# A change to a kernel

A Trainium2 kernel in raw Bass. Each change is traced through the code before it is run; then its result is given, and at the end why.

## The inputs

From the reference program:

~~~python
kernel_name = 'mk_xattn_seq_d4_seqx_r8_c7eb1f'
~~~

The reference program's inputs, by name, type and shape:

~~~text
x: float32 [4, 256, 256]
ctx_2048: float32 [4, 256, 256]
mask_BxS2_ik0: int32 [4, 256]
mask_1x1xSxS2_fc1: float32 [1, 1, 256, 256]
mask_Bx1xSxS2_ff1: float32 [4, 1, 256, 256]
mask_Bx1xSxS2_ff0: float32 [4, 1, 256, 256]
L0_xattn_q_w: float32 [256, 256]
L0_xattn_q_b: float32 [256]
L0_xattn_kv_w: float32 [256, 512]
L0_xattn_kv_b: float32 [512]
L0_xattn_out_w: float32 [256, 256]
L0_xattn_out_b: float32 [256]
L0_xattn_postnorm_w: float32 [256]
L0_xattn_mlp_w1: float32 [256, 1024]
L0_xattn_mlp_b1: float32 [1024]
L0_xattn_mlp_w2: float32 [1024, 256]
L0_xattn_mlp_b2: float32 [256]
L1_xattn_ln1_scale: float32 [256]
L1_xattn_ln1_offset: float32 [256]
L1_xattn_wq1: float32 [256, 2048]
L1_xattn_bq1: float32 [2048]
L1_xattn_wk1: float32 [256, 2048]
L1_xattn_bk1: float32 [2048]
L1_xattn_wv1: float32 [256, 2048]
L1_xattn_bv1: float32 [2048]
L1_xattn_wo1: float32 [2048, 256]
L1_xattn_bo1: float32 [256]
L1_xattn_bias_k1: float32 [1, 1, 16, 128]
L1_xattn_bias_v1: float32 [1, 1, 16, 128]
L1_xattn_ln2_scale: float32 [256]
L1_xattn_ln2_offset: float32 [256]
L1_xattn_wq2: float32 [256, 2048]
L1_xattn_bq2: float32 [2048]
L1_xattn_wk2: float32 [256, 2048]
L1_xattn_bk2: float32 [2048]
L1_xattn_wv2: float32 [256, 2048]
L1_xattn_bv2: float32 [2048]
L1_xattn_wo2: float32 [2048, 256]
L1_xattn_bo2: float32 [256]
L1_xattn_bias_k2: float32 [1, 1, 16, 128]
L1_xattn_bias_v2: float32 [1, 1, 16, 128]
L1_xattn_ln_mlp_scale: float32 [256]
L1_xattn_ln_mlp_offset: float32 [256]
L1_xattn_w_fc1: float32 [256, 1024]
L1_xattn_b_fc1: float32 [1024]
L1_xattn_w_fc2: float32 [1024, 256]
L1_xattn_b_fc2: float32 [256]
L2_xattn_ln1_s: float32 [256]
L2_xattn_ln1_b: float32 [256]
L2_xattn_w_qkv: float32 [256, 768]
L2_xattn_b_qkv: float32 [768]
L2_xattn_w_ao: float32 [256, 256]
L2_xattn_b_ao: float32 [256]
L2_xattn_ln2_s: float32 [256]
L2_xattn_ln2_b: float32 [256]
L2_xattn_w_q: float32 [256, 256]
L2_xattn_b_q: float32 [256]
L2_xattn_w_kv: float32 [256, 512]
L2_xattn_b_kv: float32 [512]
L2_xattn_w_co: float32 [256, 256]
L2_xattn_b_co: float32 [256]
L2_xattn_ln3_s: float32 [256]
L2_xattn_ln3_b: float32 [256]
L2_xattn_w1: float32 [256, 1024]
L2_xattn_b1: float32 [1024]
L2_xattn_w2: float32 [1024, 256]
L2_xattn_b2: float32 [256]
L3_xattn_Wq: float32 [256, 256]
L3_xattn_bq: float32 [256]
L3_xattn_Wk: float32 [256, 64]
L3_xattn_bk: float32 [64]
L3_xattn_Wv: float32 [256, 64]
L3_xattn_bv: float32 [64]
L3_xattn_Wo: float32 [256, 256]
L3_xattn_bo: float32 [256]
L3_xattn_gamma: float32 [256]
L3_xattn_beta: float32 [256]
~~~

## The kernel

This version passes the check below. Parts that the changes do not touch are left out, as marked.

~~~python
from contextlib import ExitStack
import concourse.bass as bass
from concourse import mybir
ALU = mybir.AluOpType
ACT = mybir.ActivationFunctionType
AX = mybir.AxisListType
F32 = mybir.dt.float32
I32 = mybir.dt.int32
P = 128
B = 4
T = 256
D = 256
KT = D // P
QT = T // P
F = 4 * D
FT = F // P
QUAD = 4
# ... lines 18 to 22 left out
NORM_AT = 5
STARTED = ["m_gelu", "m_out", "m_y", "b_kq", "b_v", "b_exp", "b_tout", "b_oout", "b_yout"]
# ... lines 25 to 29 left out
COLS = ["q0", "k0", "b10", "post", "ln1s", "ln1o", "ln2s", "ln2o", "lnms", "lnmo", "b11",
        "l2s1", "l2b1", "q2", "k2", "l2s2", "l2b2", "q2c", "k2c", "l2s3", "l2b3", "b12", "q3", "k3",
        "bq1", "bk1", "key1", "bq2", "bk2", "key2"]
WIDTHS = dict.fromkeys(COLS, KT) | dict.fromkeys(["b10", "b11", "b12"], FT) | {"k3": 1} | dict.fromkeys(
    ["bq1", "bk1", "key1", "bq2", "bk2", "key2"], G1 * H1)
ROWS = ["v0", "o0", "m0", "o1", "o2", "m1", "v2", "o2s", "v2c", "o2c", "m2", "v3", "o3", "gamma", "beta"]
# ... lines 36 to 40 left out
    def at(self, name, turn, k=0):
        return turn * self.per[name] + (self.base[name] + k)
    def since(self, name, turn, k):
        return self.at(name, turn, max(k, 0))
class Part:
    def __init__(self, name, b, vrow, orow, w, self_kv, before, norm):
        self.name, self.b, self.vrow, self.orow, self.w, self.self_kv = name, b, vrow, orow, w, self_kv
        self.before, self.norm = before, norm
        self.qcol, self.kcol = "q" + name, "k" + name
class Small:
    def __init__(self, name, parts, kv=KT, res=2, kinds="mult", scale=1.0, turn_lag=4, copy_lag=4,
                 vector_copies=(), host=None):
        self.name, self.parts, self.kv, self.res, self.kinds, self.scale = name, parts, kv, res, kinds, scale
# ... lines 54 to 58 left out
        self.units = QUAD * self.vqs
        self.count = len(parts) * self.units
# ... lines 61 to 64 left out
    def unit(self, u):
        p, n = divmod(u, self.units)
        i, n = divmod(n, QUAD * self.tile_vqs)
        half, n = divmod(n, QUAD * self.res)
        return p, i, half, n // QUAD, n % QUAD
    def pv_slot(self, vq):
        return QUAD * vq + 10
# ... lines 72 to 77 left out
    def after(self, slot):
        return slot - 1 if self.kinds == "mult" else slot | (QUAD - 1)
    def invert_slot(self, tile):
        return (tile + 1) * self.units // 2 + (1 if self.kinds == "mult" else 3)
    def last_slot(self):
        return self.norm_slot(len(self.parts) - 1) | (QUAD - 1)
    def loads(self):
        return ["q"] + [f"k{i}" for i in range(2 if self.kv == 4 else 1)] + [f"v{i}" for i in range(self.kv // 2)]
    def projected(self, slot):
        p, s = divmod(slot, self.units)
        at = [3, 6, 13] if self.kinds == "mult" else [2, 6, 14] if len(self.loads()) == 3 else [2, 6, 14, 22, 26]
# ... lines 89 to 92 left out
    def _bank_uses(self):
        out = [(n, 0) for n in self.loads()]
        for slot in range(self.last_slot() + 1):
# ... lines 96 to 105 left out
    def before(self, m):
        same = [x for x in range(m) if self.bank_of(x) == self.bank_of(m)]
        return self.uses[same[-1]] if same else None
    def evacuated(self, what, p):
        by_scalar = what[0] == "k"
        mine = sum(w != "n" and (w[0] == "k") == by_scalar for w, _ in self.uses[:self.use(what, p) + 1])
        return ("a_kout" if by_scalar else "a_pout"), mine
# ... lines 113 to 117 left out
SMALL = [
    Small("0", [Part("0", b, "v0", "o0", 0, False, None, "l0") for b in range(B)], kv=4, kinds="add", scale=1.0 / 16,
          vector_copies=(0, 4)),
    Small("2", [Part("2", b, "v2", "o2s", 1, True, "l21", "l22") for b in range(B)]
          + [Part("2c", b, "v2c", "o2c", 0, False, "l22", "l23") for b in range(B)],
          scale=0.25, turn_lag=5, copy_lag=3, host="l21"),
    Small("3", [Part("3", b, "v3", "o3", 1, False, "l3t", "l3") for b in range(B)], res=4, kinds="add",
          scale=8.0 ** -0.5, vector_copies=(0, 3, 6), host="l3t"),
]
NORMS = dict(
    l0=("rms", 1e-6, "post", None, "v"), l11=("ln", 1e-5, "ln1s", "ln1o", "s"), l12=("ln", 1e-5, "ln2s", "ln2o", "s"),
    l1m=("ln", 1e-5, "lnms", "lnmo", "s"), l21=("ln", 1e-5, "l2s1", "l2b1", "s"),
    l22=("ln", 1e-5, "l2s2", "l2b2", "s"), l23=("ln", 1e-5, "l2s3", "l2b3", "s"), l3t=("raw", 0.0, None, None, "s"),
    l3=("last", 1e-6, None, None, None))
ADDED = [("a0", 0), ("a0", 1), ("a0", 2), ("m0", 0), ("a0", 3), ("m0", 1), ("m0", 2), ("m0", 3)] + [
    (n, b) for n in ("b11", "b12", "m1", "a2") for b in range(B)] + [
    ("a2c", b) for b in range(B)] + [("m2", b) for b in range(B)] + [("a3", b) for b in range(B)]
def build(nc, a):
    ctx = ExitStack()
    with ctx:
# ... lines 138 to 140 left out
        def sem(name):
            if name not in sems:
                sems[name] = ctx.enter_context(nc.semaphore(name))
            return sems[name]
# ... lines 145 to 158 left out
        w_m2 = sb("w_m2", [P, FT, D])
# ... lines 160 to 213 left out
        def small_stage(c):
            units, tiles, copies = c.count, c.tiles, sum(c.by_vector(u) for u in range(c.count))
            uses = [w for w, _ in c.uses if w != "n"]
            return stage(1, dict(
                a_maskin0=0 if c.name == "0" else 32, a_maskin1=0 if c.name == "0" else 32, a_mask=5 if c.name == "2" else B,
                a_proj=len(uses), a_kout=sum(w[0] == "k" for w in uses), a_pout=sum(w[0] != "k" for w in uses), a_scores=units,
                a_masked=units if c.kinds == "mult" else 0, a_max=units, a_exp=units, a_t=units,
                a_tout=units - copies, a_toutv=copies, a_pv=units // QUAD, a_inv=tiles, a_recip=tiles, a_rt=tiles,
# ... lines 222 to 228 left out
        def mlp_stage():
            return stage(B, dict(m_h=FT, m_gelu=FT, m_y=1, m_out=1))
# ... lines 231 to 236 left out
        S = {}
# ... lines 238 to 241 left out
        S["m1"] = mlp_stage()
        S["a2"] = small_stage(SMALL[1])
        S["m2"] = mlp_stage()
        S["a3"] = small_stage(SMALL[2])
        for name in NORMS:
            S[name] = norm_stage(name)
        def end(st, name, turns=1):
            return S[st].base[name] + turns * S[st].per[name]
        def added(eng, st, b):
            eng.wait_ge(sem("r_add"), ADDED.index((st, b)) + 1)
        def rows_turned(eng, name, b):
            s = "l_h" + NORMS[name][4]
            eng.wait_ge(sem(s), S[name].at(s, 0, b + 1))
        block = ctx.enter_context(nc.Block())
        @block.sync
        def _(sp):
# ... lines 258 to 278 left out
            def group_weights(j, g):
                bs, side = S[f"b1{j}"], g % 2
                before, n = (bs, g - 1) if g >= 2 else (S["b11"], G1 - 1 + g) if j == 2 else (None, 0)
                if before:
                    sp.wait_ge(sem("b_kqp"), before.at("b_kqp", 0, n * HEADS // G1))
                    sp.wait_ge(sem("b_vp"), before.at("b_vp", 0, n * 2 * B))
                load(g_qkv[side][:, :, :, :], a[f"g{j}"][g], f"c_qkv{side}")
                if before:
                    sp.wait_ge(sem("b_v"), before.at("b_v", 0, n * 2 * B))
                load(g_bv[:, side, :], a[f"gbv{j}"][g].to_broadcast([P, H1 * P]), f"c_bv{side}")
                if before:
                    sp.wait_ge(sem("b_yh"), before.at("b_yh", 0, n * HEADS // G1))
                    sp.wait_ge(sem("c_key"), before.at("c_key", 0, n))
                load(g_o[side][:, :, :], a[f"go{j}"][g], f"c_o{side}")
                load(g_key_v[:, side, :, :], a[f"gkey{j}"][g], f"c_o{side}")
            def mask_load(st, what, b, count):
                side = (b + 1) % 2
                sp.wait_ge(sem("a_max"), count)
# ... lines 297 to 299 left out
            sp.wait_ge(sem("a_scores"), end("a0", "a_scores"))
            group_weights(1, 1)
            sp.wait_ge(sem("m_y"), end("m0", "m_y", B))
# ... lines 303 to 305 left out
            sp.wait_ge(sem("a_yout"), end("a0", "a_yout"))
# ... lines 307 to 309 left out
            a2, a3, n2, n3 = S["a2"], S["a3"], SMALL[1].units, SMALL[2].units
            mask_load(a2, "2c", 0, end("a0", "a_max"))
            for j, g in ((1, 2), (1, 3), (2, 0), (2, 1), (2, 2), (2, 3)):
                group_weights(j, g)
            sp.wait_ge(sem("m_y"), end("m1", "m_y", B))
            mlp_weights(2)
            mask_load(a2, "2c", 1, a2.at("a_max", 0, 4 * n2))
            sp.wait_ge(sem("a_yout"), a2.at("a_yout", 0, 4))
            load(w_qkv[1][:, :, :, :], a["w_3"], "s_w1")
            load(w_o[1][:, :, :], a["wo_3"], "s_w1")
            mask_load(a2, "2c", 2, a2.at("a_max", 0, 5 * n2))
            mask_load(a2, "2c", 3, a2.at("a_max", 0, 6 * n2))
            mask_load(a3, "3", 0, a2.at("a_max", 0, 7 * n2))
            mask_load(a3, "3", 1, a2.at("a_max", 0, 8 * n2))
            mask_load(a3, "3", 2, a3.at("a_max", 0, n3))
            mask_load(a3, "3", 3, a3.at("a_max", 0, 2 * n3))
# ... lines 326 to 328 left out
            sp.wait_ge(sem("l_store"), end("l3", "l_store"))
        @block.tensor
        def _(pe):
            mm = nc.tensor.matmul
            def turn_rows(name, b, out):
                if NORMS[name][0] == "raw":
                    pe.wait_ge(sem("m_out"), S["m2"].at("m_out", b, 1))
# ... lines 336 to 343 left out
            def attention(c):
                st = S["a" + c.name]
                def keys(p, k, t):
                    x = c.parts[p]
                    src = hT if x.self_kv or t >= QT else ctxT
                    return src[:, x.b, k, t % QT * P:(t % QT + 1) * P]
                def free(use):
                    was = c.before(use)
                    if was and was[0] == "n":
                        name, b = (c.host, B - 1) if was[1] < 0 else (c.parts[was[1]].norm, c.parts[was[1]].b)
                        rows_turned(pe, name, b)
                    elif was:
                        name, count = c.evacuated(*was)
                        pe.wait_ge(sem(name), st.at(name, 0, count))
                def project(what, p, n):
                    x = c.parts[p]
                    w, b = w_qkv[x.w], x.b
                    m = c.use(what, p)
                    out = bank[c.bank_of(m)]
                    if n == 0:
                        free(m)
                        if what == "q" and x.before:
                            rows_turned(pe, x.before, b)
                        if what == "q" and c.name == "0" and b == 1:
                            pe.wait_ge(sem("s_rest"), 32)
                        if what == "q" and x.name == "2c" and b == 0:
                            pe.wait_ge(sem("s_w0"), 32)
                    if what == "q":
                        for k in range(KT):
                            last = mm(out[:, n * T:(n + 1) * T], w[:, 0, k, n * P:(n + 1) * P],
                                      hT[:, b, k, :], start=(k == 0), stop=(k == KT - 1))
                    elif what[0] == "k":
                        if c.name == "0" and b == 0:
                            pe.wait_ge(sem("s_ctx"), 16)
                        i = int(what[1]) if c.kv == 4 else n
                        src = [ctxT, hT][n] if c.kv == 4 else hT if x.self_kv else ctxT
                        if i < c.ktiles:
                            for k in range(KT):
                                last = mm(out[:, n * T:(n + 1) * T], w[:, 1, k, i * P:(i + 1) * P],
                                          src[:, b, k, :], start=(k == 0), stop=(k == KT - 1))
                            if i == c.ktiles - 1 and c.kv != 4:
                                last.then_inc(sem("a_proj"), 1)
                    else:
                        for k in range(KT):
                            last = mm(out[:, n * T:n * T + c.vw], keys(p, k, 2 * int(what[1]) + n),
                                      w[:, 2, k, 0:c.vw], start=(k == 0), stop=(k == KT - 1))
                    if n == 1 and (what[0] != "k" or c.kv == 4):
                        last.then_inc(sem("a_proj"), 1)
                def scores(first):
                    free = "a_masked" if c.kinds == "mult" else "a_max"
                    if first >= QUAD:
                        pe.wait_ge(sem(free), st.at(free, 0, first))
                    for part in range(QT // c.halves):
                        for u in range(first, first + QUAD):
# ... lines 398 to 400 left out
                            out = bank[u % QUAD][:, part * T:(part + 1) * T] if c.halves == 1 else bank[u % QUAD][:, :]
# ... lines 402 to 405 left out
                def transposes(u):
                    pe.wait_ge(sem("a_exp"), st.at("a_exp", 0, u + 1))
                    if u >= 2:
                        name, count = c.copied(u - 2)
                        pe.wait_ge(sem(name), st.at(name, 0, count))
# ... lines 411 to 416 left out
                def times_v(vq):
                    for u in range(QUAD * vq, QUAD * (vq + 1)):
                        name, count = c.copied(u)
                        if u == QUAD * vq + 3 or c.by_vector(u) != c.by_vector(u + 1):
                            pe.wait_ge(sem(name), st.at(name, 0, count))
# ... lines 422 to 426 left out
                    for t in range(c.kv):
                        for u in range(QUAD * vq, QUAD * (vq + 1)):
# ... lines 429 to 453 left out
                        last.then_inc(sem("a_proj"), 1)
                def slot(s):
                    if s < c.count and s % QUAD == 0:
                        if s % c.units == 0:
                            p, n = s // c.units, [w for w in c.loads() if w[0] == "k"][-1]
                            pe.wait_ge(sem("a_kout"), st.at("a_kout", 0, c.evacuated(n, p)[1]))
                            pe.wait_ge(sem("a_pout"), st.at("a_pout", 0, c.evacuated("q", p)[1]))
                        scores(s)
                    if s == c.turn_lag:
                        pe.wait_ge(sem("a_pout"), st.at("a_pout", 0, c.evacuated(c.loads()[-1], 0)[1]))
                        if c.name == "0":
                            pe.wait_ge(sem("s_const"), 64)
                        else:
                            pe.wait_ge(sem("m_out"), end("m1" if c.name == "2" else "m2", "m_out", B))
                    for p in c.normed(s):
                        free(c.use("n", p))
                        name, b = (c.host, B - 1) if p < 0 else (c.parts[p].norm, c.parts[p].b)
                        turn_rows(name, b, bank[7])
                    for vq in range(c.count // QUAD):
                        if c.pv_slot(vq) == s:
                            times_v(vq)
                    if 0 <= s - c.turn_lag < c.count:
                        transposes(s - c.turn_lag)
                    for tile in range(c.tiles):
                        if c.tile_slot(tile) == s:
                            reciprocals(tile)
                    for p in range(len(c.parts)):
                        for q in range(QT):
                            if c.y_slot(p) + q == s:
                                outputs(p, q)
                    for n in range(2):
                        for what, p in c.projected(s - n) if s >= n else []:
                            project(what, p, n)
                if c.name == "0":
                    for what in c.loads():
# ... lines 489 to 495 stand in the diff
                    for f in range(FT + 2):
                        if b == 0 and after:
                            for s in {1: [2, 3], 2: [4, 5, 6], 4: [7, 8, 9, 10, 11],
                                      8: range(12, c.last_slot() - c.count + 1)}.get(f, []):
                                after(c.count + s)
                        elif b == 0 and f == 8:
                            turn_rows(before, B - 1, bank[7])
                        elif b >= 1 and f == NORM_AT:
                            if b == 1:
# ... lines 505 to 510 stand in the diff
                                if n == 1:
                                    pe.wait_ge(sem("b_oout"), end("b12", "b_oout"))
                                else:
                                    pe.wait_ge(sem("a_oout"), end("a2", "a_oout"))
# ... lines 515 to 528 stand in the diff
                            pe.wait_ge(sem("m_gelu"), st.since("m_gelu", b, f - 3))
                            if b == 0 and f == 2 and n == 1:
                                pe.wait_ge(sem("b_yout"), end("b12", "b_yout"))
                            if b == 0 and f == 0 and n != 1:
                                pe.wait_ge(sem("a_max"), end("a" + c.name, "a_max"))
                            for k in range(KT):
                                last = mm(bank[f % 4][:, 0:T], w_m1[:, k, f * P:(f + 1) * P],
                                          hT[:, b, k, :], start=(k == 0), stop=(k == KT - 1))
                            last.then_inc(sem("m_h"), 1)
                        if f >= 2:
                            if f == 2:
                                pe.wait_ge(sem("m_out"), st.at("m_out", b))
                                if b == 0 and n != 1:
                                    for name in ("a_tout", "a_toutv"):
                                        pe.wait_ge(sem(name), end("a" + c.name, name))
                            pe.wait_ge(sem("m_gelu"), st.at("m_gelu", b, f - 1))
                            for q in range(QT):
                                last = mm(bank[4 + q][:, 0:D], h1T[:, f - 2, q * P:(q + 1) * P],
                                          w_m2[:, f - 2, :], start=(f == 2), stop=(f == FT + 1))
                    last.then_inc(sem("m_y"), 1)
            def wide(j, before, own):
                st = S[f"b1{j}"]
                def weights(name, g, count):
                    pe.wait_ge(sem(f"{name}{g % 2}"), st.at(f"{name}{g % 2}", 0, count * (g // 2 + 1)))
                def kq(n):
                    u, h = divmod(n, H1)
                    g, b = divmod(u, B)
                    out = bank[KQ_BANK]
                    if n % (B * H1) == 0:
                        weights("c_qkv", g, 16)
                    if g == 0 and h == 0:
                        rows_turned(pe, before, b)
                    pe.wait_ge(sem("b_kq"), st.at("b_kq", 0, n))
                    for k in range(KT):
                        mm(out[:, 0:T], g_qkv[g % 2][:, 1, k, h * P:(h + 1) * P], ctxT[:, b, k, :],
                           start=(k == 0), stop=(k == KT - 1))
# ... lines 565 to 601 left out
                def project(n):
                    u, h = divmod(n, H1)
                    g, b = divmod(u, B)
                    if n % (B * H1) == 0:
                        weights("c_o", g, 32)
                    if h == 0:
                        pe.wait_ge(sem("b_yout"), st.at("b_yout", 0, u))
                    pe.wait_ge(sem("b_oout"), st.at("b_oout", 0, n + 1))
                    with_key = h == H1 - 1 and g == G1 - 1
                    for q in range(QT):
                        last = mm(bank[Y_BANK[q]][:, 0:D], oT1[:, n % H1, q * P:(q + 1) * P], g_o[g % 2][:, h, :],
                                  start=(h == 0), stop=(h == H1 - 1 and not with_key))
                    if with_key:
                        pe.wait_ge(sem("d_tout"), st.at("d_tout", 0, b + 1))
                        pe.wait_ge(sem("c_keyout"), st.at("c_keyout", 0, G1))
                        for q in range(QT):
                            last = mm(bank[Y_BANK[q]][:, 0:D], p_keyT[:, b, q * P:(q + 1) * P], key_out[:, :],
                                      start=False, stop=True)
                    last.then_inc(sem("b_yh"), 1)
# ... lines 621 to 634 left out
                if j == 1:
                    pe.wait_ge(sem("m_gelu"), end("m0", "m_gelu", B))
                else:
                    rows_turned(pe, before, B - 2)
# ... lines 639 to 644 left out
                if j == 1:
                    pe.wait_ge(sem("m_out"), end("m0", "m_out", B))
                for n in range(HEADS):
# ... lines 648 to 651 left out
                    if n == 0:
                        pe.wait_ge(sem("b_v"), st.at("b_v", 0, 2))
                        turn_rows(before, B - 1, bank[V_BANK])
# ... lines 655 to 658 left out
                    if h == 0 and u > UNITS - B:
                        b = u - (UNITS - B) - 1
                        if u == UNITS - B + 1:
                            pe.wait_ge(sem("b_v"), st.at("b_v", 0, 2 * u + 2))
                        else:
                            rows_turned(pe, own, b - 1)
                        learned_weights(b)
                    times_v(n)
                    if h in (1, 2) and u + 1 < UNITS:
                        if h == 1 and u == 0:
                            rows_turned(pe, before, B - 1)
                        if h == 1 and u in (2, 6, 10, 12):
                            pe.wait_ge(sem("c_keyout"), st.at("c_keyout", 0, [2, 6, 10, 12].index(u) + 1))
                        if h == 1 and u > UNITS - B:
                            pe.wait_ge(sem("d_tout"), st.at("d_tout", 0, u - (UNITS - B)))
                        values(u + 1, h - 1)
                    if n >= 1:
                        project(n - 1)
                    if h == H1 - 1 and u > UNITS - B:
                        if u + 1 < UNITS:
                            pe.wait_ge(sem("b_v"), st.at("b_v", 0, 2 * u + 4))
                        else:
                            pe.wait_ge(sem("d_tout"), st.at("d_tout", 0, B - 1))
                        turn_rows(own, u - (UNITS - B) - 1, bank[V_BANK])
                rows_turned(pe, own, B - 2)
                learned_weights(B - 1)
                project(HEADS - 1)
            pe.wait_ge(sem("s_first"), 80)
            c = SMALL[0]
            slot, _ = attention(c)
            for s in range(c.count + 2):
                slot(s)
            mlp(0, "l0", "l11", slot, c)
            wide(1, "l11", "l12")
            wide(2, "l12", "l1m")
            pe.wait_ge(sem("d_tout"), end("b12", "d_tout"))
# ... lines 695 to 711 stand in the diff
            def take_rows(name, b, src):
                kind, eps, scale, offset, by = NORMS[name]
                act.wait_ge(sem("l_t"), S[name].at("l_t", 0, b + 1))
                for k in range(KT):
                    last = nc.scalar.activation(hT[:, b, k, :], src[:, k * T:(k + 1) * T], ACT.Identity,
                                                bias=col(offset, k) if offset else 0.0,
                                                scale=col(scale, k) if scale else 1.0)
                last.then_inc(sem("l_hs"), 1)
            def keys_of(c):
                st = S["a" + c.name]
                def keys(what, p):
                    m = c.use(what, p)
                    act.wait_ge(sem("a_proj"), st.at("a_proj", 0, c.proj(what, p)))
                    if p >= 2:
                        act.wait_ge(sem("a_scores"), st.at("a_scores", 0, (p - 1) * c.units))
                    src, bias = bank[c.bank_of(m)], c.parts[p].kcol
                    if c.kv == 4:
                        i = int(what[1])
                        last = nc.scalar.activation(kT[:, p % 2, i, :], src[:, :], ACT.Identity, bias=col(bias, i))
                    else:
                        for i in range(c.ktiles):
                            last = nc.scalar.activation(kT[:, p % 2, i, 0:T], src[:, i * T:(i + 1) * T], ACT.Identity,
                                                        bias=col(bias, i))
                    last.then_inc(sem("a_kout"), 1)
                return keys
            def attention(c):
                st, keys = S["a" + c.name], keys_of(c)
                def exps(u):
                    p, i, half, r, j = c.unit(u)
                    tile = 2 * p + i
                    act.wait_ge(sem("a_max"), st.at("a_max", 0, u + 1))
                    if tile >= 2 and u % (c.units // 2) == 0:
                        act.wait_ge(sem("a_inv"), st.at("a_inv", 0, tile - 1))
                    for q in ([half] if c.halves == 2 else range(QT)):
                        s = probs[:, u % PROBS, :] if c.halves == 2 else probs[:, u % PROBS, q * T:(q + 1) * T]
                        k = 0 if c.halves == 2 else q
                        last = nc.scalar.activation(s, s, ACT.Exp, bias=negmax[:, u % PROBS, k:k + 1], scale=-1.0,
                                                    accum_out=sums[:, tile % 2, q, j * c.res + r:j * c.res + r + 1])
                    last.then_inc(sem("a_exp"), 1)
                def turned(u):
                    act.wait_ge(sem("a_t"), st.at("a_t", 0, u + 1))
                    if u >= TURNED:
                        act.wait_ge(sem("a_pv"), st.at("a_pv", 0, (u - TURNED) // QUAD + 1))
                    nc.scalar.activation(pT[:, u % TURNED, :], bank[4 + u % 2][:, :], ACT.Copy).then_inc(sem("a_tout"), 1)
                if c.name == "0":
                    for what in c.loads():
                        if what[0] == "k":
                            keys(what, 0)
                for slot in range(c.count + c.copy_lag):
                    if slot >= c.copy_lag and not c.by_vector(slot - c.copy_lag):
                        turned(slot - c.copy_lag)
                    if slot < c.count:
                        exps(slot)
                    ahead = slot - 1 + c.turn_lag - c.copy_lag
                    for p in [p for x in range(ahead if slot else 0, ahead + 1) for p in c.normed(x)]:
                        name, b = (c.host, B - 1) if p < 0 else (c.parts[p].norm, c.parts[p].b)
                        if NORMS[name][4] == "s":
                            take_rows(name, b, bank[7])
                    for what, p in c.projected(ahead) if ahead >= 0 else []:
                        if what[0] == "k":
                            keys(what, p)
            def mlp(n, gelu, before, own, keys=None):
                st = S[f"m{n}"]
                for b in range(B):
                    act.wait_ge(sem("m_y"), st.at("m_y", b))
                    for f in range(FT):
# ... lines 778 to 789 stand in the diff
                def kq(n):
                    u, h = divmod(n, H1)
                    at = u // B * H1 + h
                    act.wait_ge(sem("b_kqp"), st.at("b_kqp", 0, n + 1))
                    if n >= 2:
                        act.wait_ge(sem("b_scores"), st.at("b_scores", 0, 2 * (n - 1)))
                    src = bank[KQ_BANK]
                    nc.scalar.activation(kT1[:, n % 2, 0:T], src[:, 0:T], ACT.Identity, bias=col(f"bk{j}", at))
                    nc.scalar.activation(kT1[:, n % 2, T:K1], col(f"key{j}", at), ACT.Copy)
                    nc.scalar.activation(qT1[:, n % 2, :], src[:, T:2 * T], ACT.Identity, bias=col(f"bq{j}", at))\
                        .then_inc(sem("b_kq"), 1)
                def exps(n):
                    act.wait_ge(sem("b_negmax"), st.at("b_negmax", 0, n + 1))
                    if n >= 2:
                        act.wait_ge(sem("b_t"), st.at("b_t", 0, n - 1))
                    for q in range(QT):
                        last = nc.scalar.activation(probs1[:, n % 2, q, :], bank[q][:, 0:K1], ACT.Exp,
                                                    bias=stats1[:, n % 2, 1, q:q + 1], scale=scale,
                                                    accum_out=stats1[:, n % 2, 2, q:q + 1])
                    last.then_inc(sem("b_exp"), 1)
                def turned(n):
                    act.wait_ge(sem("b_t"), st.at("b_t", 0, n + 1))
                    if n >= 2:
                        act.wait_ge(sem("b_pv"), st.at("b_pv", 0, n - 1))
                    nc.scalar.activation(pT1[:, n % 2, :, :].rearrange("p t q -> p (t q)"), bank[T_BANK][:, :],
                                         ACT.Copy).then_inc(sem("b_tout"), 1)
                def learned_weights(b):
                    act.wait_ge(sem("d_t"), st.at("d_t", 0, b + 1))
                    nc.scalar.activation(p_keyT[:, b, :], bank[V_BANK][0:G1 * H1, 0:T], ACT.Copy).then_inc(sem("d_tout"), 1)
                kq(0)
                exps(0)
                kq(1)
                for n in range(HEADS):
                    u, h = divmod(n, H1)
                    turned(n)
                    if n + 1 < HEADS:
                        exps(n + 1)
                    if n == 0:
                        take_rows(before, B - 1, bank[V_BANK])
# ... lines 829 to 832 left out
                    if h == H1 - 1 and u > UNITS - B:
                        take_rows(own, u - (UNITS - B) - 1, bank[V_BANK])
# ... lines 835 to 837 left out
            mlp(0, ACT.Gelu_apprx_tanh, "l0", "l11")
            wide(1, "l11", "l12")
            wide(2, "l12", "l1m")
            mlp(1, ACT.Gelu, "l1m", "l21", keys_of(SMALL[1]))
            attention(SMALL[1])
            mlp(2, ACT.Gelu_apprx_tanh, "l23", "l3t", keys_of(SMALL[2]))
# ... lines 844 to 847 left out
        def _(dve):
            v = nc.vector
            def row_stats(name, b, src):
# ... lines 851 to 863 left out
                if kind == "rms":
                    v.tensor_tensor(ms[:, at], mv[:, at, 0], mv[:, at, 0], ALU.mult).then_inc(sem("l_ms"), 1)
# ... lines 866 to 870 left out
            def norm_rows(name, b, src):
# ... lines 872 to 875 left out
                if kind == "last":
                    for q in range(b * QT, (b + 1) * QT):
                        last = v.scalar_tensor_tensor(z[:, q, :], src[:, q, :], mv[:, q, 0:1], row("gamma"),
                                                      ALU.subtract, ALU.mult)
# ... lines 880 to 883 left out
                for q in range(b * QT, (b + 1) * QT):
                    if kind == "rms":
                        last = v.tensor_scalar(z[:, q, :], src[:, q, :], rstd[:, q:q + 1], None, ALU.mult)
                    elif kind == "ln":
                        last = v.tensor_scalar(z[:, q, :], src[:, q, :], mv[:, q, 0:1], rstd[:, q:q + 1],
                                               ALU.subtract, ALU.mult)
                    else:
                        last = v.scalar_tensor_tensor(z[:, q, :], z[:, q, :], rstd[:, q:q + 1], row("beta"),
                                                      ALU.mult, ALU.add)
                last.then_inc(sem("l_out" if kind == "last" else "l_z"), 1)
            def take_rows(name, b, src):
                kind, eps, scale, offset, by = NORMS[name]
                dve.wait_ge(sem("l_t"), S[name].at("l_t", 0, b + 1))
                for k in range(KT):
                    last = v.tensor_scalar(hT[:, b, k, :], src[:, k * T:(k + 1) * T], col(scale, k), None, ALU.mult)
                last.then_inc(sem("l_hv"), 1)
            def projections_of(c):
                st = S["a" + c.name]
                def queries(p):
# ... lines 903 to 907 left out
                    for i in range(KT):
                        for r in range(c.res):
                            last = v.tensor_scalar(q_res[:, p % 2, i * c.res + r, :], src[:, i * T:(i + 1) * T],
                                                   col(c.parts[p].qcol, i), marks[c.res][:, r:r + 1], ALU.add, ALU.mult)
# ... lines 912 to 929 left out
            def attention(c):
# ... lines 931 to 938 left out
                def times_mask(u):
                    p = c.unit(u)[0]
                    if u % c.units == 0:
                        dve.wait_ge(sem("a_mask"), st.at("a_mask", 0, mask_count(p)))
                    dve.wait_ge(sem("a_scores"), st.at("a_scores", 0, u + 1))
                    if u >= PROBS:
                        dve.wait_ge(sem("a_t"), st.at("a_t", 0, u - PROBS + 1))
                    v.tensor_tensor(probs[:, u % PROBS, :], bank[u % QUAD][:, :],
                                    mask_m[:, mask_side(p), :], ALU.mult).then_inc(sem("a_masked"), 1)
                def maxima(u):
                    p = c.unit(u)[0]
                    if c.kinds == "mult":
# ... lines 951 to 958 left out
                    src = out if c.kinds == "mult" else bank[u % QUAD][:, :]
# ... lines 960 to 965 left out
                def turned(u):
                    dve.wait_ge(sem("a_t"), st.at("a_t", 0, u + 1))
                    if u >= TURNED:
                        dve.wait_ge(sem("a_pv"), st.at("a_pv", 0, (u - TURNED) // QUAD + 1))
                    v.tensor_copy(pT[:, u % TURNED, :], bank[4 + u % 2][:, :]).then_inc(sem("a_toutv"), 1)
                def invert(tile):
                    n = 4 * c.res
                    dve.wait_ge(sem("a_exp"), st.at("a_exp", 0, (tile + 1) * c.units // 2))
                    v.reciprocal(recip[:, :, 0:n], sums[:, tile % 2, :, 0:n]).then_inc(sem("a_inv"), 1)
                    dve.wait_ge(sem("a_inv"), st.at("a_inv", 0, tile + 1))
                    if tile >= 2:
                        dve.wait_ge(sem("a_rt"), st.at("a_rt", 0, tile - 1))
                    for q in range(QT):
                        last = v.tensor_copy(recips[:, tile % 2, q, :].rearrange("p (n d) -> p n d", d=c.dh),
                                             recip[:, q, 0:n].rearrange("p (n o) -> p n o", o=1)
                                             .to_broadcast([P, n, c.dh]))
                    last.then_inc(sem("a_recip"), 1)
                def outputs(tile):
                    dve.wait_ge(sem("a_rt"), st.at("a_rt", 0, tile + 1))
                    v.tensor_copy(recipT[:, :], bank[6][:, T:2 * T]).then_inc(sem("a_rout"), 1)
                    if tile >= 4:
                        dve.wait_ge(sem("a_proj"), st.at("a_proj", 0, c.proj("y", tile // 2 - 2)))
                    dve.wait_ge(sem("a_rout"), st.at("a_rout", 0, tile + 1))
                    v.tensor_tensor(oT[:, tile // 2 % 2, tile % 2, :], bank[6][:, 0:T], recipT[:, :], ALU.mult)\
                        .then_inc(sem("a_oout"), 1)
                def add_outputs(p):
                    x = c.parts[p]
                    added(dve, "a" + x.name, x.b)
                    dve.wait_ge(sem("a_proj"), st.at("a_proj", 0, c.proj("y", p)))
                    yb = dst[:, both(x.b), :]
                    v.tensor_tensor(yb, bank[7][:, :].rearrange("p (q d) -> p q d", q=QT), yb, ALU.add)\
                        .then_inc(sem("a_yout"), 1)
                    dve.wait_ge(sem("a_yout"), st.at("a_yout", 0, p + 1))
                    dve.sem_inc(sem("a_pout"), 1)
                    row_stats(x.norm, x.b, dst)
                if c.name == "0":
                    queries(0)
                    dve.wait_ge(sem("s_const"), 64)
                    for what in c.loads():
# ... lines 1005 to 1016 stand in the diff
                        norm_rows(c.host, B - 1, x_rows)
                    if 0 <= slot - c.copy_lag < c.count and c.by_vector(slot - c.copy_lag):
                        turned(slot - c.copy_lag)
                    for tile in range(c.tiles):
                        if c.invert_slot(tile) == slot:
                            invert(tile)
                        if c.after(c.tile_slot(tile)) == slot:
                            outputs(tile)
                    for p, x in enumerate(c.parts):
                        if c.after(c.y_slot(p) + 1) == slot:
                            add_outputs(p)
                        if c.after(c.y_slot(p) + 1) + 2 == slot:
                            norm_rows(x.norm, x.b, dst)
                        if c.after(c.norm_slot(p)) == slot and NORMS[x.norm][4] == "v":
                            take_rows(x.norm, x.b, bank[7])
                    for s in range(max(slot - 4, 0), slot + 1):
                        for what, p in c.projected(s):
                            if c.after(s + 1) == slot and what == "q":
                                queries(p)
                            elif c.after(s + 1) == slot and what[0] == "v":
                                values(what, p)
            def mlp(n, before, own, queries=None, values=None):
                st = S[f"m{n}"]
                if n == 1:
                    norm_rows(before, B - 1, x_rows)
                for b in range(B):
                    if b >= 1:
                        norm_rows(own, b - 1, x_rows)
                    if b == B - 1 and queries:
                        queries(0)
                        values("v0", 0)
                    added(dve, f"m{n}", b)
                    dve.wait_ge(sem("m_y"), st.at("m_y", b, 1))
                    for q in range(QT):
                        xq = x_rows[:, b * QT + q, :]
                        last = v.tensor_tensor(xq, bank[4 + q][:, 0:D], xq, ALU.add)
                    last.then_inc(sem("m_out"), 1)
                    if NORMS[own][0] != "raw":
                        dve.wait_ge(sem("m_out"), st.at("m_out", b, 1))
                        row_stats(own, b, x_rows)
            def wide(j, before, own):
# ... lines 1058 to 1068 left out
                def maxima(n):
# ... lines 1070 to 1074 left out
                    v.tensor_scalar(stats1[:, n % 2, 1, :], stats1[:, n % 2, 0, :], -scale, None,
                                    ALU.mult).then_inc(sem("b_negmax"), 1)
                def normalise(n):
# ... lines 1078 to 1082 left out
                    for q in range(QT):
                        at = probs1[:, n % 2, q, :]
                        last = v.tensor_scalar(at, at, stats1[:, n % 2, 3, q:q + 1], None, ALU.mult)
# ... lines 1086 to 1095 left out
                def add_outputs(u):
# ... lines 1097 to 1104 left out
                    if g == G1 - 1:
                        dve.wait_ge(sem("b_yout"), st.at("b_yout", 0, u + 1))
                        row_stats(own, b, x_rows)
# ... lines 1108 to 1118 left out
                norm_rows(before, B - 1, x_rows)
                values(0, 1)
                normalise(0)
                for n in range(HEADS):
# ... lines 1123 to 1134 left out
                    if h == 2 and u > UNITS - B:
                        norm_rows(own, u - (UNITS - B) - 1, x_rows)
# ... lines 1137 to 1140 left out
            mlp(0, "l0", "l11")
            wide(1, "l11", "l12")
            wide(2, "l12", "l1m")
            dve.wait_ge(sem("s_rows"), 16)
            mlp(1, "l1m", "l21", *projections_of(SMALL[1]))
            attention(SMALL[1])
            mlp(2, "l23", "l3t", *projections_of(SMALL[2]))
            attention(SMALL[2])
        @block.gpsimd
        def _(pool):
# ... lines 1151 to 1154 left out
            def first_mask(b):
                if b >= 2:
                    pool.wait_ge(sem("a_max"), S["a0"].at("a_max", 0, (b - 1) * SMALL[0].units))
                nc.gpsimd.tensor_scalar(mask_a[:, b % 2, 0:T], mask_i[:, b, :], 0.0, BIG, ALU.is_equal, ALU.mult)\
                    .then_inc(sem("a_mask"), 1)
            def additive(c, what, b):
# ... lines 1161 to 1166 left out
                if c.kinds == "mult":
                    ins = nc.gpsimd.tensor_scalar(to, of, -1.0, 10000.0 / c.scale, ALU.add, ALU.mult)
                else:
                    ins = nc.gpsimd.tensor_scalar(to, of, 1.0 / c.scale, 0.0, ALU.mult, ALU.add)
# ... lines 1171 to 1202 left out
            for b in range(B):
                power_and_bias("l1m", b, "m1")
            def after2(slot):
                c = SMALL[1]
                if slot == 12:
                    pool.wait_ge(sem("l_z"), S["l21"].at("l_z", 0, B))
# ... lines 1209 to 1216 left out
                for p, x in enumerate(c.parts):
                    if slot == c.after(c.y_slot(p) + 1):
                        power(x.norm, x.b)
                    if slot == c.after(c.y_slot(p) + 1) + 3:
                        pool.wait_ge(sem("l_z"), S[x.norm].at("l_z", 0, x.b + 1))
                        bias("o2c" if x.norm == "l22" else "m2", x.b)
            def after3(slot):
                c = SMALL[2]
                if slot == 12:
                    pool.wait_ge(sem("l_t"), S["l3t"].at("l_t", 0, B))
# ... lines 1227 to 1230 left out
                for p, x in enumerate(c.parts):
                    if slot == c.after(c.y_slot(p) + 1):
                        power(x.norm, x.b)
            additive(SMALL[1], "2", 0)
            for b in range(B - 1):
                power_and_bias("l21", b, "o2s")
            power("l21", B - 1)
            for slot in range(SMALL[1].last_slot() + 1):
                after2(slot)
            for b in range(B - 1):
                pool.wait_ge(sem("l_t"), S["l3t"].at("l_t", 0, b + 1))
                bias("o3", b)
            for slot in range(SMALL[2].last_slot() + 1):
                after3(slot)
def _layouts(i):
# ... lines 1246 to 1299 left out
    cols = dict(q0=L0["q_b"], k0=kvb0[:, 0], b10=L0["mlp_b1"], post=L0["postnorm_w"], ln1s=L1["ln1_scale"],
# ... lines 1301 to 1306 left out
    rows = dict(v0=kvb0[:, 1], o0=L0["out_b"], m0=L0["mlp_b2"], o1=L1["bo1"], o2=L1["bo2"], m1=L1["b_fc2"],
                v2=bv2, o2s=L2["b_ao"], v2c=bvc, o2c=L2["b_co"], m2=L2["b2"],
# ... lines 1309 to 1324 left out
~~~

## The check

Each version is built for the chip and then run in the instruction-level simulator with its race detector on. The run must end, and the outputs must be finite and agree with the reference within bounds. A version can fail by a data race, a semaphore race, a deadlock, NaN or inf, wrong values, a read of memory that it has not written, or a refusal by the build. The simulator fills memory that was never written with NaN and refuses most reads of bytes that still belong to an earlier tile.

## Change 1, to the kernel above

~~~diff
--- before.py
+++ after.py
@@ -489,7 +489,7 @@
                         project(what, 0, 0)
                         project(what, 0, 1)
                 return slot, project
-            def mlp(n, before, own, after=None, c=None, project=None):
+            def mlp(n, before, own, after=None, c=None, following=None, project=None):
                 st = S[f"m{n}"]
                 pe.wait_ge(sem("s_wm"), 32 * (n + 1))
                 for b in range(B):
@@ -505,6 +505,9 @@
                                 rows_turned(pe, before, B - 1)
                             else:
                                 rows_turned(pe, own, b - 2)
+                            if b == B - 1 and project:
+                                k = S["a2" if n == 1 else "a3"]
+                                pe.wait_ge(sem("a_kout"), k.at("a_kout", 0, 1))
                             turn_rows(own, b - 1, bank[7])
                         if b == B - 1 and project:
                             if f == 1:
@@ -515,14 +518,18 @@
                                 project("q", 0, 0)
                             elif f == 2:
                                 project("q", 0, 1)
+                            elif f == 3:
+                                rows_turned(pe, own, b - 2)
+                                project("k0", 0, 0)
+                            elif f == 4:
+                                project("k0", 0, 1)
                             elif f == 7:
-                                rows_turned(pe, own, b - 1)
-                                project("k0", 0, 0)
+                                project("v0", 0, 0)
                             elif f == 8:
-                                project("k0", 0, 1)
-                                project("v0", 0, 0)
+                                project("v0", 0, 1)
                             elif f == 9:
-                                project("v0", 0, 1)
+                                pe.wait_ge(sem("m_gelu"), st.at("m_gelu", b, FT))
+                                following(0)
                         if f < FT:
                             if f == 0:
                                 rows_turned(pe, before, b)
@@ -695,17 +702,17 @@
             pe.wait_ge(sem("s_w1"), 32)
             c = SMALL[1]
             slot, project = attention(c)
-            mlp(1, "l1m", "l21", project=project)
-            pe.wait_ge(sem("m_gelu"), end("m1", "m_gelu", B))
-            for s in range(c.count + 2):
+            mlp(1, "l1m", "l21", following=slot, project=project)
+            rows_turned(pe, "l21", B - 2)
+            for s in range(1, c.count + 2):
                 slot(s)
             last, after = c, slot
             pe.wait_ge(sem("s_w1"), 64)
             c = SMALL[2]
             slot, project = attention(c)
-            mlp(2, "l23", "l3t", after, last, project)
-            pe.wait_ge(sem("m_gelu"), end("m2", "m_gelu", B))
-            for s in range(c.last_slot() + 1):
+            mlp(2, "l23", "l3t", after, last, slot, project)
+            rows_turned(pe, "l3t", B - 2)
+            for s in range(1, c.last_slot() + 1):
                 slot(s)
         @block.scalar
         def _(act):
@@ -778,12 +785,12 @@
                         act.wait_ge(sem("m_h"), st.at("m_h", b, f + 1))
                         nc.scalar.activation(h1T[:, f, :], bank[f % 4][:, 0:T], gelu,
                                              bias=col(f"b1{n}", f)).then_inc(sem("m_gelu"), 1)
+                        if b == B - 1 and f == NORM_AT and keys:
+                            keys("k0", 0)
                         if b >= 1 and f == NORM_AT + 1:
                             take_rows(own, b - 1, bank[7])
                     if b == 0 and NORMS[before][4] == "s":
                         take_rows(before, B - 1, bank[7])
-                    if b == B - 1 and keys:
-                        keys("k0", 0)
             def wide(j, before, own):
                 st = S[f"b1{j}"]
                 scale = P ** -0.5
@@ -1005,12 +1012,13 @@
                         if what[0] == "v":
                             values(what, 0)
                 if c.kinds == "mult":
-                    for u in range(QUAD):
-                        times_mask(u)
+                    times_mask(0)
                 for slot in range(c.last_slot() + 1):
                     if slot < c.count:
                         maxima(slot)
-                        if c.kinds == "mult" and slot % QUAD == 3 and slot + 1 < c.count:
+                        if c.kinds == "mult" and slot < 3:
+                            times_mask(slot + 1)
+                        elif c.kinds == "mult" and slot % QUAD == 3 and slot + 1 < c.count:
                             for u in range(slot + 1, slot + 1 + QUAD):
                                 times_mask(u)
                     if slot == 3 and c.host:
~~~

### Trace

1. The hunks in order.
 - PE `mlp` signature gains `following`.
 - PE `mlp`, branch `elif b >= 1 and f == NORM_AT`: for the last batch with `project` set, a new wait on `a_kout` stands before `turn_rows(own, b - 1, bank[7])`.
 - PE `mlp`, last batch: `k0` moves from f = 7, 8 to f = 3, 4; `v0` moves to f = 7, 8; f = 9 waits on `m_gelu` and calls `following(0)`. The wait before `k0` becomes `rows_turned(pe, own, b - 2)`.
 - PE main program: `slot` is passed as `following`; the wait on all of `m_gelu` becomes `rows_turned(..., B - 2)`; the slot loops start at 1.
 - ACT `mlp`: `keys("k0", 0)` moves from after the last batch's f loop to inside it, after f == `NORM_AT`.
 - DVE `attention`: the four opening `times_mask` calls are spread over slots 0 to 2 (`probs`, banks 0 to 3, `a_masked`).

2. Constants. `F = 4 * D` is 1024, `FT = F // P` is 8, `B` is 4 and `NORM_AT` is 5. The PE loop `for f in range(FT + 2)` runs f = 0..9, the ACT loop `for f in range(FT)` runs f = 0..7. For `m1` and `m2`, `m_h` and `m_gelu` advance 8 per batch, from `mlp_stage`. With base H, batch 3 starts at H + 24.

3. `k0` at f = 3 on PE, batch 3. Is hT ready? `project("k0", 0, 0)` for stage 2 reads `hT[:, 0, k, :]`, since Part "2" has `self_kv` True. `rows_turned(pe, own, b - 2)` waits for own batch 1, counted in order after batch 0. ACT performs that `take_rows(own, 1, bank[7])` in batch 2 at f = 6, before batch 3 work on either queue needs it. The data read is ordered and the wait is met. The bank comes from `c.bank_of(m)`, whose table is left out. If it is bank 7, its preceding user is batch 1's turned rows, and the same wait covers their evacuation. At f = 4 the second half goes out and `if i == c.ktiles - 1 and c.kv != 4` or an equivalent increments `a_proj`; with `kv=KT` that is the non-4 branch. So `a_proj` for `k0` can be reached after f = 4.

4. The new PE wait at f = 5. Lines: `k = S["a2" if n == 1 else "a3"]`, then `pe.wait_ge(sem("a_kout"), k.at("a_kout", 0, 1))`. Could an earlier stage already have met the count? `at` returns `turn * per + base + k`. `small_stage` gives a0 `a_kout=sum(w[0] == "k" for w in uses)`: loads k0 and k1 for four parts, 8. The stage base is left out in its construction, but `at` is the same absolute count that `project`'s `free` and `slot` use for waits on this stage. The threshold is thus the first increment of this stage's own `a_kout`. The only printed increment is `last.then_inc(sem("a_kout"), 1)` in ACT's `keys`. The wait needs `keys("k0", 0)` of this very stage.

5. Where ACT reaches that call. Its batch 3 loop reads, in order: `act.wait_ge(sem("m_h"), st.at("m_h", b, f + 1))`, the gelu activation that increments `m_gelu`, then `if b == B - 1 and f == NORM_AT and keys: keys("k0", 0)`. The call follows the f = 5 gelu. That gelu needs `m_h` at H + 24 + 6 = H + 30. The question is who makes the thirtieth increment.

6. PE trips in batch 3. Within one f the order is: the norm branch, the projections, then `if f < FT:` with the h matmuls ending in `last.then_inc(sem("m_h"), 1)`, then the f >= 2 second-layer matmuls.
 - f = 0: `m_h` becomes H + 25.
 - f = 1: H + 26, with the f == 1 projection preparation.
 - f = 2: H + 27; `m_gelu` at f - 1 = 1 is supplied by ACT's f = 0.
 - f = 3: H + 28, after `k0` half 0.
 - f = 4: H + 29, after `k0` half 1.
 - f = 5: first the norm branch. `rows_turned(pe, own, 1)` passes; then the `a_kout` wait; only after it come `turn_rows`, and then the h matmul that would bring H + 30.
 So the thirtieth increment stands behind the `a_kout` wait on the PE queue.

7. Can anything break the circle? PE waits for `a_kout`, raised only in `keys`; ACT sits at f = 5 waiting for `m_h` >= H + 30, raised only after PE's wait. The architecture page of the Trainium skill says that each engine has its own instruction stream and that engines synchronize only through semaphores. PE's ability to pull weight loads ahead is not a way out: the tensor-engine page states that matmuls stay in program order, and the increment belongs to the matmul following the wait. ACT is strict FIFO per that page. No other printed instruction increments `m_h` or `a_kout`. The cycle closes regardless of timing.

8. Does the branch really execute? `mlp(1, "l1m", "l21", following=slot, project=project)` sets `project`, and ACT's `mlp(1, ACT.Gelu, "l1m", "l21", keys_of(SMALL[1]))` sets `keys`. In batch 3, `b == 0 and after` and `b == 0 and f == 8` are false, so f == 5 enters the branch. `mlp(0, ...)` passes no `project`, so stage 0 gets by. The first hang is in `m1`.

9. The remaining places. At f = 9, `following(0)` requires `a_kout` and `a_pout` of q, and scores go to banks 0 to 3 after all gelus by the added `m_gelu` wait at FT; that order would hold. It includes slot 0 only, so the main loops from 1 do not skip or repeat a slot. On DVE, slot 0 issues `maxima(0)` then `times_mask(1)`, slot 1 issues `times_mask(2)`, slot 2 issues `times_mask(3)`; slot 3 resumes with 4 to 7. Each mask product therefore precedes its maximum. None of this is reached.

10. Might another fault come earlier? Before batch 3, f = 5 of `m1`, the changed work that has run is q unchanged and `k0` at f = 3 and 4, checked in step 3 apart from the unseen bank table. DVE meanwhile has `queries(0)` available, then waits in `values("v0", 0)` for `v0` from PE f = 7 and 8; it joins the stall rather than helping. The forecast is a hang: the `a_kout` wait was put one trip too early for ACT's f = 5 position of `keys`, and PE and ACT wait on each other on every schedule.

Verdict before the run: it deadlocks (chance of passing: 3 in 100).

### Result

The version deadlocked.

~~~text
DeadlockException: Deadlock detected!
simulate(): machine quiescent with 34 timeline(s) still parked — deadlock:
  core 0 I-11328: parked on SemWait { wait: SyncWait { sync_type: semaphore, id: 150, ant_name: Some("m_h"), wait_mode: sem_ge_imm, wait_value: Some(62), wait_reg: None }, receive_overhead_ns: 8 }
  core 0 I-152: parked on SemWait { wait: SyncWait { sync_type: semaphore, id: 108, ant_name: Some("m_y"), wait_mode: sem_ge_imm, wait_value: Some(9), wait_reg: None }, receive_overhead_ns: 0 }
[cut]
~~~

## Trying a fix

Step 6 found it: `m_h` >= 62 is its H + 30, with H = 32, ACT's batch 3, f = 5 wait. The separate `m_y` >= 9 is likely SP or DVE starved of `m1`'s last batch. `keys("k0", 0)` must follow gelu 4, keeping the `a_kout` guard before bank 7 is rewritten.

~~~diff
--- before.py
+++ after.py
@@ -786,5 +786,5 @@
                         nc.scalar.activation(h1T[:, f, :], bank[f % 4][:, 0:T], gelu,
                                              bias=col(f"b1{n}", f)).then_inc(sem("m_gelu"), 1)
-                        if b == B - 1 and f == NORM_AT and keys:
+                        if b == B - 1 and f == NORM_AT - 1 and keys:
                             keys("k0", 0)
                         if b >= 1 and f == NORM_AT + 1:
~~~

PE finishes both `k0` halves before its f = 4 `m_h` increment, so ACT can run gelu 4, then `keys`, and release PE at f = 5. The same shared line mends `m1` and `m2`. No count changes. The remaining risk is in code the hang hid: `v0` at f = 7 rests on the left-out bank table, likely bank 6, and `following(0)` brings scores ahead of the last `m_y`. Chance of passing: 86 in 100.

The patched version passed the check.

The run confirms that the cycle is gone and that nothing it hid fails the check; the patched version was not run on a chip. The patch cures the fault and gives up none of the change. "must follow gelu 4" is too strong: the second `k0` half is issued at PE's f = 4 before that trip's h matmul, so a call after gelu 3 would also break the cycle. Bank 6 for `v0` was a guess at the left-out table. The waiter on `m_y` was also a guess: the message names no engine and the base behind the count 9 is left out, although waits of SP and DVE on `m_y` are printed. The part of the message that is printed shows only ACT's side of the cycle; PE's `a_kout` wait is read from the code.

## Why change 1 failed

A wait is deadlocked when the increment it needs stands behind it through another queue; the rule comes from the code, where neither wait has an increment outside the cycle. Before the change, PE had no `a_kout` wait in this branch, and ACT called `keys` only after its whole f loop. A chip would hang too: the Trainium skill's page on debugging hangs names unsatisfiable semaphore waits as a cause. That is not run.

The trace in hindsight. The forecast was right, by the right cause; steps 5 to 7 decided it. Step 1 is loose in "the four opening `times_mask` calls are spread over slots 0 to 2": `times_mask(0)` stays before the loop and three calls move; step 9 has the right order. Step 3 left the bank of `k0` open because the table is left out. Step 10 relied on a left-out body for DVE's wait in `values`. The patched version keeps the early projections and `following(0)`, so the simulator found no fault in them on its run.

To carry over. When a wait is added, or the increment that it needs is moved, check that this increment is reached without needing, directly or through other engines, any increment that stands behind the wait; here comparing the trip of `keys` with the trip of the PE wait suffices.
